# A change to a kernel

A Trainium2 kernel in Tile for eight cores. Each change is traced through the code before it is run; then its result is given, and at the end why.

## The inputs

From the reference program:

~~~python
kernel_name = 'mk_seq_preln_d1_jaxref_r4_06a885'
_drawn_inputs = setup_float32
def setup_float32(seed: int=0):
    np.random.seed(seed)
    _w = jnp.asarray
    def _L0_attn_setup():
        import jax, jax.numpy as jnp
        import numpy as np
        D_MODEL = 256
        H = 4
        DK = 128
        DV = 64
        EPS = 1e-05
        SCALE = DK ** (-0.5)
        def _delta_rule(q, k, v, beta):
            b = q.shape[0]
            qt = jnp.moveaxis(q, 1, 0)
            kt = jnp.moveaxis(k, 1, 0)
            vt = jnp.moveaxis(v, 1, 0)
            bt = jnp.moveaxis(beta, 1, 0)
            S0 = jnp.zeros((b, H, DK, DV), q.dtype)
            def step(S, inp):
                q_t, k_t, v_t, b_t = inp
                pred = jnp.einsum('bhk,bhkv->bhv', k_t, S)
                delta = (v_t - pred) * b_t[..., None]
                S = S + k_t[..., :, None] * delta[..., None, :]
                o_t = jnp.einsum('bhk,bhkv->bhv', q_t, S)
                return (S, o_t)
            _, o = jax.lax.scan(step, S0, (qt, kt, vt, bt))
            return jnp.moveaxis(o, 0, 1)
        key = jax.random.key(0)
        ks = jax.random.split(key, 8)
        w = lambda k, i, o: jax.random.normal(k, (i, o), jnp.float32) * 2.0 ** (-2.5) * (6.0 / (i + o)) ** 0.5 * 2
        return {'x': jax.random.normal(ks[0], (2, 1024, D_MODEL), jnp.float32), 'Wq': w(ks[1], D_MODEL, H * DK), 'Wk': w(ks[2], D_MODEL, H * DK), 'Wv': w(ks[3], D_MODEL, H * DV), 'Wb': w(ks[4], D_MODEL, H), 'Wg': w(ks[5], D_MODEL, H * DV), 'Wo': w(ks[6], H * DV, D_MODEL), 'norm_w': jnp.ones((DV,), jnp.float32)}
    _L0_attn_in = _L0_attn_setup()
    def _L0_ffn_setup():
        import jax, jax.numpy as jnp
        import numpy as np
        B, S, D, E, K = (4, 512, 256, 8, 2)
        H = 4 * D
        key = jax.random.key(0)
        k0, k1, k2, k3 = jax.random.split(key, 4)
        x = jax.random.normal(k0, (B, S, D), dtype=jnp.float32)
        router_w = jax.random.normal(k1, (E, D), dtype=jnp.float32) * 0.02
        w1 = jax.random.normal(k2, (E, H, D), dtype=jnp.float32) * 0.02
        w2 = jax.random.normal(k3, (E, D, H), dtype=jnp.float32) * 0.02
        return {'x': x, 'router_w': router_w, 'w1': w1, 'w2': w2}
    _L0_ffn_in = _L0_ffn_setup()
    _d = {'L0_attn_x': _L0_attn_in['x'], 'L0_attn_Wq': _L0_attn_in['Wq'], 'L0_attn_Wk': _L0_attn_in['Wk'], 'L0_attn_Wv': _L0_attn_in['Wv'], 'L0_attn_Wb': _L0_attn_in['Wb'], 'L0_attn_Wg': _L0_attn_in['Wg'], 'L0_attn_Wo': _L0_attn_in['Wo'], 'L0_attn_norm_w': _L0_attn_in['norm_w'], 'L0_ffn_router_w': _L0_ffn_in['router_w'], 'L0_ffn_w1': _L0_ffn_in['w1'], 'L0_ffn_w2': _L0_ffn_in['w2']}
    _x0 = _d['L0_attn_x']
    _d['L0_attn_x'] = jax.random.normal(jax.random.fold_in(jax.random.key(0), 1), (8, 512, 256), dtype=_x0.dtype)
    del _x0
    return _d
def setup_float32(seed=0):
    import zlib
    import numpy as np
    out = dict(_drawn_inputs(seed))
    spreads = {'L0_attn_norm_w': (1.0, 0.2)}
    factors = {}
    for name, (base, spread) in spreads.items():
        noise = np.random.default_rng([zlib.crc32(name.encode()), seed]).standard_normal(out[name].shape)
        drawn = base * np.exp(spread * noise) if base else spread * noise
        out[name] = jnp.asarray(drawn.astype(out[name].dtype))
    for name, factor in factors.items():
        out[name] = (out[name] * factor).astype(out[name].dtype)
    return out
def setup_inputs():
    return {k: jnp.asarray(v).astype(jnp.bfloat16) for k, v in setup_float32(0).items()}
~~~

## The kernel

This version passes the check below. Parts that the changes do not touch are left out, as marked.

~~~python
import numpy as np
import concourse.bass as bass
import concourse.tile as tile
from concourse import mybir
from concourse.kernels.custom_comms.operand import DstId, remote_transfer
from concourse.libnrt import PhysicalAddress, get_dma_mask_from_physical, logical_to_physical_core_id
BF = mybir.dt.bfloat16
F32 = mybir.dt.float32
F16 = mybir.dt.float16
U16 = mybir.dt.uint16
U32 = mybir.dt.uint32
I32 = mybir.dt.int32
ACT = mybir.ActivationFunctionType
OP = mybir.AluOpType
AX = mybir.AxisListType
H, DK, DV, E, CAP = 4, 128, 64, 8, 96
NCH = 4
NS = E * CAP // 128
NHF = 2
NXI = 4
NARM = 256
NEX = 3
S0 = NEX * CAP // 128
def input_shard_spec():
    return {"L0_attn_x": (("core_a", "core_b", "hbm"), None, None)}
class Sched:
    def __init__(self, banks):
        self.free = {}
        self.done = {}
        self.banks = [(0.0, b) for b in banks]
        self.ready = []
        self.parked = {}
        self.seq = 0
        self.now = 0.0
    def add(self, gen, prio=0.0, t=0.0, lag=0.0):
        self.ready.append([t, prio, self.seq, gen, None, 0, lag])
        self.seq += 1
    def sig(self, key, extra=0.0):
        self.done[key] = self.now + extra
    def give(self, bank):
        self.banks.append((self.now, bank))
        self.cur[5] = 0
    def start(self, g):
        t, req = g[0], g[4]
        if req is None:
            return t, None
        kind = req[0]
        if kind == "wait":
            for k in req[1]:
                if k not in self.done:
                    return None, None
                t = max(t, self.done[k])
            return t, None
        if kind in ("bank", "PEB"):
            if len(self.banks) <= (2 if g[1] >= 1 else 0):
                return None, None
            b = min(self.banks)
            t = max(t, b[0])
            return (t if kind == "bank" else max(t, self.free.get("PE", 0.0))), b
        if kind == "any":
            best = None
            for e, d in req[1].items():
                s = max(t, self.free.get(e, 0.0))
                if best is None or s + d < best[0]:
                    best = (s + d, s, e, d)
            return best[1], best
        return max(t, self.free.get(kind, 0.0)), None
    slack = .08
    def pe(self, t):
        return 1.0 if t < 16.0 else .65
    def engine(self, req, x):
        if req is None or req[0] in ("wait", "bank"):
            return None, 0.0
        if req[0] == "any":
            return x[2], x[3]
        return ("PE" if req[0] == "PEB" else req[0]), req[1]
    def run(self):
        while self.ready:
            cand = []
            for g in self.ready:
                s, x = self.start(g)
                if s is None:
                    continue
                e, d = self.engine(g[4], x)
                p = min(g[1], 0.0) if g[5] else g[1]
                cand.append(((max(s, g[0] + p) + g[6], g[1], g[2]), g, s, x, e, d))
            assert cand, "stuck"
            best = min(cand, key=lambda c: c[0])
            if best[4]:
                fit = [h for h in cand if h[4] == best[4] and h[2] + h[5] <= best[2] + self.slack]
                if fit:
                    best = min(fit, key=lambda c: c[0])
            _, g, s, x, _, _ = best
            req, send = g[4], None
            if req is not None:
                if req[0] in ("bank", "PEB"):
                    self.banks.remove(x)
                    send = x[1]
                    g[0] = s
                    if req[0] == "PEB":
                        g[5] = 1
                        d = req[1] * self.pe(s)
                        self.free["PE"] = s + d
                        g[0] = s + d + (0.2 if len(req) < 3 else req[2])
                elif req[0] == "wait":
                    g[0] = s
                else:
                    e, d = (x[2], x[3]) if req[0] == "any" else (req[0], req[1] * (self.pe(s) if req[0] == "PE" else 1.0))
                    self.free[e] = s + d
                    g[0] = s + d + (0.2 if len(req) < 3 else req[2])
                    send = e
            self.now = g[0]
            self.cur = g
            try:
                g[4] = g[3].send(send)
            except StopIteration:
                self.ready.remove(g)
def _consts():
    import ml_dtypes
    r = np.arange(128)
    bf = lambda a: np.asarray(a, np.float32).astype(ml_dtypes.bfloat16).view(np.uint16)
    cols = [np.eye(128)]
    f = [np.broadcast_to(np.arange(16), (128, 16)), r[:, None] + 128 * np.arange(4)[None, :],
         np.broadcast_to(CAP * np.arange(1, E + 1), (128, E)), np.full((128, 1), 1e-5), np.full((128, 1), 1e-12),
         np.full((128, 1), -0.5)]
    f32 = np.ascontiguousarray(np.concatenate(f, 1).astype(np.float32)).view(np.uint16)
    first = np.ascontiguousarray(np.concatenate([bf(np.eye(128)), f32], 1))
    cols = [(r[None, :] >= r[:, None]), (r[None, :] > r[:, None]), np.ones((128, 128))]
    for s in (1, 2, 4, 8, 16, 32, 64):
        blk = r // s
        ev = r[(blk % 2) == 0]
        cols.append(blk[:, None] == (ev // s)[None, :] + 1)
    od = r[(r % 2) == 1]
    cols.append(r[:, None] == od[None, :] - 1)
    cols.append(np.broadcast_to(CAP * np.arange(E) / 128, (128, E)))
    tok = np.broadcast_to(np.arange(512), (128, 512)).astype(np.float16).view(np.uint16)
    second = np.ascontiguousarray(np.concatenate([bf(np.concatenate(cols, 1)), tok], 1))
    return first, second
def kernel(tc, ins, outs):
    nc = tc.nc
    x, out = ins["L0_attn_x"], outs[0]
    can, cbn = _consts()
    cad = nc.inline_tensor(can, name="catab")
    cbd = nc.inline_tensor(cbn, name="cbtab")
    with tc.manual_schedule(), tc.tile_pool(name="cst", bufs=1) as cst, tc.tile_pool(name="big", bufs=1) as big, \
            tc.tile_pool(name="wk", bufs=4) as wk, tc.tile_pool(name="dr", bufs=1, space=bass.MemoryType.DRAM) as dr, \
            tc.tile_pool(name="ps", bufs=1, space=bass.MemoryType.PSUM) as ps:
        xt = big.tile([128, NCH, 256], BF, name="xt")
        xr = x[0].rearrange("(c p) d -> p c d", p=128)
        ca = cst.tile([128, can.shape[1]], U16, name="ca")
        c16 = cst.tile([128, cbn.shape[1]], U16, name="c16")
        wkt = big.tile([128, 2, 512], BF, name="wkt")
        wqt = big.tile([128, 2, 512], BF, name="wqt")
        wvg = big.tile([128, 2, 512], BF, name="wvg")
        wbt = big.tile([128, 2, 4], BF, name="wbt")
        wot = big.tile([128, 2, 256], BF, name="wot")
        rwt = big.tile([8, 256], BF, name="rwt")
        nwt = big.tile([128, 1], BF, name="nwt")
        kp = lambda w: w[:, :].rearrange("(k p) n -> p k n", p=128)
        nw2 = ins["L0_attn_norm_w"][:].rearrange("(p o) -> p o", o=1)
        nc.sync.dma_start(xt[:, 0], xr[:, 0])
        nc.scalar.dma_start(xt[:, 1:4], xr[:, 1:4])
        nc.sync.dma_start(ca[:], cad[:, :])
        nc.scalar.add_instruction(mybir.InstLoadActFuncSet(
            name=nc.get_next_instruction_name(), engine=mybir.EngineType.Activation, ins=[], outs=[], act_func_set_id=6))
        nc.sync.dma_start(wkt[:], kp(ins["L0_attn_Wk"]))
        nc.sync.dma_start(wbt[:], kp(ins["L0_attn_Wb"]))
        nc.sync.dma_start(c16[:], cbd[:, :])
        nc.sync.dma_start(wqt[:], kp(ins["L0_attn_Wq"]))
        nc.sync.dma_start(wvg[:, :, 0:256], kp(ins["L0_attn_Wv"]))
        nc.sync.dma_start(wvg[:, :, 256:512], kp(ins["L0_attn_Wg"]))
        nc.sync.dma_start(wot[:], kp(ins["L0_attn_Wo"]))
        nc.sync.dma_start(rwt[:], ins["L0_ffn_router_w"][:, :])
        nc.sync.dma_start(nwt[0:64], nw2)
        nc.sync.dma_start(nwt[64:128], nw2)
        w1T = [big.tile([128, 2, 1024], BF, name=f"w1T{e}") for e in range(E)]
        w2T = [big.tile([128, 8, 256], BF, name=f"w2T{e}") for e in range(E)]
        for e in range(E):
            nc.sync.dma_start_transpose(w1T[e][:], ins["L0_ffn_w1"][e])
            nc.sync.dma_start_transpose(w2T[e][:], ins["L0_ffn_w2"][e])
        ident = ca[:, 0:128].bitcast(BF)
        cf = ca[:, 128:].bitcast(F32)
        iota8, iotah, tokc, capn, eps5, eps12 = cf[:, 0:8], cf[:, 0:NS], cf[:, 16:20], cf[:, 20:28], cf[:, 28:29], cf[:, 29:30]
        mhalf = cf[:, 30:31]
        cb = c16[:].bitcast(BF)
        causal, triu, ones = (cb[:, i * 128:(i + 1) * 128] for i in range(3))
        maskc = {s: c16[:, 384 + 64 * i:448 + 64 * i] for i, s in enumerate((1, 2, 4, 8, 16, 32, 64))}
        mask1t = c16[:, 832:896]
        capb = cb[:, 896:904]
        iotat = c16[:, 904:1416].bitcast(F16)
        iota16 = iotat[:, 0:128]
        x1 = big.tile([128, NCH, 256], F32, name="x1")
        xd = [dr.tile([256, 256], BF, name=f"xd{i}") for i in range(2)]
        tki = [big.tile([128, NS], U32, name=f"tki{i}") for i in range(2)]
        sw = [big.tile([128, 2, NS], F32, name=f"sw{i}") for i in range(2)]
        x2T = big.tile([128, 2, 512], BF, name="x2T")
        oh = big.tile([128, NCH, 2, 8], BF, name="oh")
        fl = big.tile([128, NCH, 8], F32, name="fl")
        e8 = big.tile([128, NCH, 8], F32, name="e8")
        Z = big.tile([128, NCH], F32, name="Z")
        xhi = big.tile([128, NCH, 256], BF, name="xhi")
        mine = xhi
        xlo = big.tile([128, NCH, 256], BF, name="xlo")
        x2n = [big.tile([128, 256], BF, name=f"x2n{c}") for c in range(NCH)]
        Ag = big.tile([128, 2, NEX, CAP], BF, name="Ag")
        yT = [big.tile([128, 2, NS * 128], BF, name=f"yT{i}") for i in range(2)]
        every = big.tile([128, 7, NCH, 256], BF, name="every")
        xgT = [big.tile([128, 2, NS * 128], BF, name=f"xgT{i}") for i in range(2)]
        wv = big.tile([128, NCH, 2], F32, name="wv")
        cnt = big.tile([128, 1], I32, name="cnt")
        cnf = big.tile([128, 2], F32, name="cnf")
        xg = [[big.tile([128, 256], BF, name=f"xg{i}_{s}") if s >= (0 if i else S0) else None for s in range(NS)] for i in range(2)]
        sc = Sched([f"P{i}" for i in range(8)])
        BANK = ("bank",)
        W = lambda *k: ("wait", k)
        ANY = lambda a, v: ("any", {"ACT": a, "DVE": v})
        def pst(b, shape, name, dt=F32):
            return ps.tile(shape, dt, tag=b, bufs=1, name=name)
        def wt(shape, dt, name, bufs=4):
            return wk.tile(shape, dt, tag=name, bufs=bufs, name=name)
        def copy(e, dst, src):
            (nc.scalar.copy if e == "ACT" else nc.vector.tensor_copy)(dst, src)
        def ln(src, dst, tag, pool=False):
            st, mv, l = wt([128, 6], F32, tag + "st"), wt([128, 2], F32, tag + "mv"), wt([128, 1], F32, tag + "l")
            yield "DVE", .34
            nc.vector.bn_stats(st[:], src)
            yield "DVE", .07
            nc.vector.bn_aggr(mv[:], st[:])
            if pool:
                yield "POOL", .75
                nc.gpsimd.tensor_scalar(l[:], mv[:, 1:2], 1.0, 1e-5, OP.mult, OP.add)
                nc.gpsimd.tensor_tensor(l[:], l[:], mhalf, OP.pow)
            else:
                yield "ACT", .14
                nc.scalar.activation(l[:], mv[:, 1:2], ACT.Ln, bias=eps5)
                yield "ACT", .14
                nc.scalar.activation(l[:], l[:], ACT.Exp, scale=-0.5)
            yield "DVE", .3
            nc.vector.tensor_scalar(dst, src, mv[:, 0:1], l[:], OP.subtract, OP.mult)
        at_cm = tc.tile_pool(name="at", bufs=1)
        at = at_cm.__enter__()
        xnT = at.tile([128, 2, 512], BF, name="xnT")
        qT = at.tile([128, H, 512], BF, name="qT")
        kn = at.tile([128, NCH, 512], BF, name="kn")
        vt = at.tile([128, NCH, 256], BF, name="vt")
        gate = at.tile([128, NCH, 256], BF, name="gate")
        per = lambda n, k=NCH: [at.tile([128, H, 128], BF, name=f"{n}{c}") for c in range(k)]
        kT, Pm, Nt, WT, Dm, DT = (per(n) for n in ("kT", "Pm", "Nt", "WT", "D", "DT"))
        LV = (2, 4, 8, 16, 32, 64)
        XI = {(s, g): at.tile([128, 2, H, 128], BF, tag=f"L{g}{i}", name=f"XI{s}_{g}") for g in range(2) for i, s in enumerate(LV)}
        rwT = at.tile([128, 2, 8], BF, name="rwT")
        l1 = at.tile([128, NCH, H], F32, name="l1")
        sv = at.tile([128, NCH, H], F32, name="sv")
        sk = at.tile([128, NCH, H], F32, name="sk")
        ss = at.tile([128, NCH, H], F32, name="ss")
        oss = at.tile([128, NCH, H], F32, name="oss")
        idb = ident.unsqueeze(1).to_broadcast([128, H, 128])
        def g_pool():
            yield W("ca")
            for g in range(2):
                for c in (2 * g, 2 * g + 1):
                    yield "POOL", .55, 0.0
                    nc.gpsimd.tensor_copy(Dm[c][:], idb)
                    yield "POOL", .55, 0.0
                    nc.gpsimd.tensor_copy(DT[c][:], idb)
                    sc.sig(("D", c), .2)
                for s in LV:
                    for b in range(2):
                        yield "POOL", .55, 0.0
                        nc.gpsimd.tensor_copy(XI[s, g][:, b], idb)
                        sc.sig(("XI", s, 2 * g + b), .2)
            for k in range(2):
                yield "POOL", .9
                nc.gpsimd.tensor_scalar(wot[:, k], wot[:, k], nwt[:], None, OP.mult)
            sc.sig("wo")
        def g_ln(c):
            yield W(f"x{c}")
            xn = wt([128, 256], BF, "xn")
            yield from ln(xt[:, c], xn[:], "a")
            b = yield "PEB", .21
            pt = pst(b, [128, 2, 128], "pt", BF)
            for k in range(2):
                nc.tensor.transpose(pt[:, k], xn[:, k * 128:k * 128 + 128], ident)
            yield "DVE", .2
            nc.vector.tensor_copy(xnT[:, :, c * 128:c * 128 + 128], pt[:])
            sc.give(b)
            sc.sig(("xnT", c))
        def g_beta():
            yield W("wb", *[("xnT", c) for c in range(NCH)])
            b = yield "PEB", .2
            psB = pst(b, [128, NCH, H], "psB")
            for c in range(NCH):
                for k in range(2):
                    nc.tensor.matmul(psB[:, c], xnT[:, k, c * 128:c * 128 + 128], wbt[:, k], start=k == 0, stop=k == 1)
            yield "DVE", .08
            nc.vector.tensor_scalar(l1[:], psB[:], -1.0, 44.0, OP.mult, OP.min)
            sc.give(b)
            yield "ACT", .14
            nc.scalar.activation(l1[:], l1[:], ACT.Exp)
            yield "ACT", .14
            nc.scalar.activation(l1[:], l1[:], ACT.Ln, bias=1.0)
            sc.sig("l1")
            yield "ACT", .14
            nc.scalar.activation(sv[:], l1[:], ACT.Exp, scale=-0.5)
            sc.sig("sv")
        def halves(ap, s, odd):
            return ap.rearrange("p h (b two s) -> p h b two s", two=2, s=s)[:, :, :, odd, :]
        def halves2(ap, s, odd):
            return ap.rearrange("p (b two s) -> p b two s", two=2, s=s)[:, :, odd, :]
        def mk(m, s):
            return m.rearrange("p (b s) -> p b s", s=s).unsqueeze(1).to_broadcast([128, H, 64 // s, s])
        def cmp_(ap, s):
            return ap.rearrange("p h (b s) -> p h b s", s=s)
        def g_k(c):
            cs = slice(c * 128, c * 128 + 128)
            yield W("wk", ("xnT", c))
            b = yield "PEB", .85
            pk = pst(b, [128, H, 128], "pk")
            for k in range(2):
                nc.tensor.matmul(pk[:].rearrange("p h d -> p (h d)"), xnT[:, k, cs], wkt[:, k], start=k == 0, stop=k == 1)
            sq = wt([128, 128], BF, "sq", 1)
            for h in range(H):
                e = yield "any", {"ACT": .25, "DVE": .37}, (0.0 if h < H - 1 else .2)
                if e == "ACT":
                    nc.scalar.activation(sq[:], pk[:, h], ACT.Square, scale=DK ** -0.5, accum_out=ss[:, c, h:h + 1])
                else:
                    st6, mv2 = wt([128, 6], F32, "st6", 2), wt([128, 2], F32, "mv2", 2)
                    nc.vector.bn_stats(st6[:], pk[:, h])
                    nc.vector.bn_aggr(mv2[:], st6[:])
                    nc.vector.scalar_tensor_tensor(ss[:, c, h:h + 1], mv2[:, 0:1], mv2[:, 0:1], mv2[:, 1:2], OP.mult, OP.add)
            yield "ACT", .14
            nc.scalar.activation(sk[:, c], ss[:, c], ACT.Ln, bias=eps12, scale=float(DK))
            yield W("l1")
            yield "DVE", .07
            nc.vector.tensor_add(sk[:, c], sk[:, c], l1[:, c])
            yield "ACT", .14
            nc.scalar.activation(sk[:, c], sk[:, c], ACT.Exp, scale=-0.5)
            e = yield ANY(1.0, .6)
            if e == "ACT":
                for h in range(H):
                    nc.scalar.mul(kn[:, c, h * 128:h * 128 + 128], pk[:, h], sk[:, c, h:h + 1])
            else:
                nc.vector.tensor_tensor(kn[:, c].rearrange("p (h d) -> p h d", h=H), pk[:],
                                        sk[:, c].unsqueeze(2).to_broadcast([128, H, 128]), OP.mult)
            sc.give(b)
            b = yield "PEB", .43
            pt = pst(b, [128, H, 128], "pkt", BF)
            for h in range(H):
                nc.tensor.transpose(pt[:, h], kn[:, c, h * 128:h * 128 + 128], ident)
            yield "DVE", .33
            nc.vector.tensor_copy(kT[c][:], pt[:])
            sc.give(b)
            sc.sig(("kT", c))
            b = yield "PEB", .43
            pg = pst(b, [128, H, 128], "pg")
            for h in range(H):
                nc.tensor.matmul(pg[:, h], kT[c][:, h], kT[c][:, h])
            yield "ACT", .48
            nc.scalar.mul(Nt[c][:], pg[:], -1.0)
            sc.give(b)
            yield W(("D", c), "cb")
            yield "DVE", .34, 0.0
            nc.vector.copy_predicated(halves(Dm[c][:], 1, 0), mk(maskc[1], 1), halves(Nt[c][:], 1, 0))
            yield "DVE", .34
            nc.vector.copy_predicated(halves(DT[c][:], 1, 1), mk(mask1t, 1), halves(Nt[c][:], 1, 1))
            if c > 1:
                sc.cur[6] = .3
            for s in LV:
                xi = XI[s, c // 2][:, c % 2]
                b = yield "PEB", .21
                px = pst(b, [128, H, 64], "px")
                for h in range(H):
                    nc.tensor.matmul(px[:, h], Nt[c][:, h], halves2(Dm[c][:, h], s, 0))
                yield W(("XI", s, c))
                yield "DVE", .34
                nc.vector.copy_predicated(halves(xi, s, 0), mk(maskc[s], s), cmp_(px[:], s))
                sc.give(b)
                if s != 2:
                    yield W(("lD", c, s // 2, 1))
                for odd in ((0, 1) if s != 64 else (1,)):
                    b = yield "PEB", .21, .2
                    pd = pst(b, [128, H, 64], f"pd{odd}")
                    for h in range(H):
                        if odd:
                            nc.tensor.matmul(pd[:, h], xi[:, h], halves2(DT[c][:, h], s, 1))
                        else:
                            nc.tensor.matmul(pd[:, h], DT[c][:, h], halves2(xi[:, h], s, 0))
                    sc.add(g_lev(c, s, odd, b, pd), .01 * c, sc.now, lag=0.0 if c < 2 else .3)
                yield W(("lD", c, s, 0 if s != 64 else 1))
            sc.sig(("T", c))
            if c:
                b = yield "PEB", .43
                pw = pst(b, [128, H, 128], "pw")
                for h in range(H):
                    nc.tensor.matmul(pw[:, h], kn[:, c, h * 128:h * 128 + 128], DT[c][:, h])
                yield "ACT", .48
                nc.scalar.mul(WT[c][:], pw[:], -1.0)
                sc.give(b)
                sc.sig(("WT", c))
        def g_lev(c, s, odd, b, pd):
            e = yield ANY(.26, .33)
            copy(e, halves((DT if odd else Dm)[c][:], s, odd), cmp_(pd[:], s))
            sc.give(b)
            sc.sig(("lD", c, s, odd))
        def g_v(c):
            cs = slice(c * 128, c * 128 + 128)
            yield W("wv", "sv", ("xnT", c))
            if c > 1:
                yield W("gelu")
            b = yield "PEB", .85
            pv = pst(b, [128, 512], "pv")
            for k in range(2):
                nc.tensor.matmul(pv[:], xnT[:, k, cs], wvg[:, k], start=k == 0, stop=k == 1)
            yield "DVE", .34
            nc.vector.tensor_tensor(vt[:, c].rearrange("p (h d) -> p h d", h=H), pv[:, 0:256].rearrange("p (h d) -> p h d", h=H),
                                    sv[:, c].unsqueeze(2).to_broadcast([128, H, 64]), OP.mult)
            sc.sig(("vt", c))
            if c > 1:
                sg = wt([128, 256], BF, "sg")
                yield "ACT", .26
                nc.scalar.activation(sg[:], pv[:, 256:512], ACT.Tanh, scale=0.5)
                yield "DVE", .34
                nc.vector.scalar_tensor_tensor(gate[:, c], sg[:], 1.0, pv[:, 256:512], OP.add, OP.mult)
                sc.give(b)
            else:
                gs, eg = wt([128, 256], F32, "gs", 2), wt([128, 256], F32, "eg", 2)
                e = yield ANY(.26, .33)
                copy(e, gs[:], pv[:, 256:512])
                sc.give(b)
                yield "ACT", .31
                nc.scalar.activation(eg[:], gs[:], ACT.Exp, scale=-1.0)
                yield "POOL", .81
                nc.gpsimd.tensor_scalar(eg[:], eg[:], 1e19, None, OP.min)
                yield "ACT", .31
                nc.scalar.activation(eg[:], eg[:], ACT.Ln, bias=1.0)
                sg = wt([128, 256], BF, "sg")
                yield "ACT", .31
                nc.scalar.activation(sg[:], eg[:], ACT.Exp, scale=-1.0)
                yield "DVE", .34
                nc.vector.tensor_tensor(gate[:, c], gs[:], sg[:], OP.mult)
            sc.sig(("gate", c))
        def g_q(h):
            yield W("wq", *[("xnT", c) for c in range(NCH)])
            b = yield "PEB", .85
            pq = pst(b, [128, 512], "pq")
            for k in range(2):
                nc.tensor.matmul(pq[:], wqt[:, k, h * 128:h * 128 + 128], xnT[:, k], start=k == 0, stop=k == 1)
            e = yield ANY(.48, .6)
            if e == "ACT":
                nc.scalar.mul(qT[:, h], pq[:], DK ** -0.5)
            else:
                nc.vector.tensor_scalar(qT[:, h], pq[:], DK ** -0.5, None, OP.mult)
            sc.give(b)
            sc.sig(("q", h))
        def g_p(c):
            cs = slice(c * 128, c * 128 + 128)
            yield W(("kT", c), *[("q", h) for h in range(H)])
            b = yield "PEB", .43
            pp = pst(b, [128, H, 128], "pp")
            for h in range(H):
                nc.tensor.matmul(pp[:, h], kT[c][:, h], qT[:, h, cs])
            yield "DVE", .6
            nc.vector.tensor_tensor(Pm[c][:], pp[:], causal.unsqueeze(1).to_broadcast([128, H, 128]), OP.mult)
            sc.give(b)
            sc.sig(("P", c))
        def g_rw():
            yield W("rw")
            b = yield "PEB", .1
            pr = pst(b, [128, 2, 8], "prw", BF)
            for k in range(2):
                nc.tensor.transpose(pr[:, k], rwt[:, k * 128:k * 128 + 128], ident[0:8, 0:8])
            yield "DVE", .07
            nc.vector.tensor_copy(rwT[:], pr[:])
            sc.give(b)
            sc.sig("rwT")
        st = {}
        def g_chain():
            Sb = None
            acc = None
            for c in range(NCH):
                cs = slice(c * 128, c * 128 + 128)
                yield W(("T", c), ("vt", c))
                if c == 0:
                    bs = st["bs"] = yield BANK
                b = yield BANK
                st["po", c] = b, pst(b, [128, 2, H, 64], "ch")
                ch = st["po", c][1]
                yield "PE", .21
                for h in range(H):
                    nc.tensor.matmul(ch[:, 0, h], DT[c][:, h], vt[:, c, h * 64:h * 64 + 64], start=h == 0, stop=c == 0, skip_group_check=True)
                if c:
                    yield W(("WT", c), "Sb")
                    yield "PE", .21
                    for h in range(H):
                        nc.tensor.matmul(ch[:, 0, h], WT[c][:, h], Sb[:, h], start=False, stop=True, skip_group_check=True)
                dl = wt([128, H, 64], BF, "dl")
                yield "ACT", .26
                nc.scalar.copy(dl[:], ch[:, 0])
                if acc is None:
                    acc = st["S"] = pst(bs, [128, 512], "pS")
                    pS = acc[:, 0:256].rearrange("p (h d) -> p h d", h=H)
                Sp = Sb
                if c < NCH - 1:
                    yield "PE", .21
                    for h in range(H):
                        nc.tensor.matmul(pS[:, h], kn[:, c, h * 128:h * 128 + 128], dl[:, h], start=c == 0 and h == 0, stop=c == NCH - 2,
                                         skip_group_check=True)
                    Sb = wt([128, H, 64], BF, "Sb")
                    yield "DVE", .33
                    nc.vector.tensor_copy(Sb[:], pS)
                    sc.sig("Sb")
                    if c == NCH - 2:
                        sc.give(bs)
                yield W(("P", c))
                yield "PE", .42
                if c:
                    for h in range(H):
                        nc.tensor.matmul(ch[:, 1, h], qT[:, h, cs], Sp[:, h], start=False, stop=False, skip_group_check=True)
                for h in range(H):
                    nc.tensor.matmul(ch[:, 1, h], Pm[c][:, h], dl[:, h], start=False, stop=True, skip_group_check=True)
                sc.sig(("po", c))
        def g_post(c):
            cs = slice(c * 128, c * 128 + 128)
            yield W(("po", c), ("gate", c), "wo", "rwT")
            b, ch = st["po", c]
            po = ch[:, 1]
            osq = wt([128, 64], BF, "osq", 1)
            yield "ACT", .79
            for h in range(H):
# ... lines 530 to 535 left out
            else:
                yield "POOL", .8
                nc.gpsimd.tensor_scalar(oss[:, c], oss[:, c], 4.0 / DV, 4e-5, OP.mult, OP.add)
                nc.gpsimd.tensor_tensor(oss[:, c], oss[:, c], mhalf.to_broadcast([128, H]), OP.pow)
            og = wt([128, H * 64], BF, "og")
            if c != 1:
                yield "POOL", .7
# ... lines 543 to 554 left out
            for k in range(2):
                nc.tensor.transpose(pt[:, k], og[:, k * 128:k * 128 + 128], ident)
            ogT = wt([128, 2, 128], BF, "ogT")
            e = yield ANY(.26, .2)
            copy(e, ogT[:], pt[:])
# ... lines 560 to 579 left out
            for k in range(2):
                nc.tensor.matmul(pl[:, 0:8], x2T[:, k, cs], rwT[:, k], start=k == 0, stop=k == 1)
            mx, ix = wt([128, 8], F32, "mx"), wt([128, 8], U16, "ix")
            yield "DVE", .08
            nc.vector.max(mx[:], pl[:, 0:8])
            yield "DVE", .08
            nc.vector.max_index(ix[:], mx[:], pl[:, 0:8])
# ... lines 587 to 591 left out
            if c < 2:
                nm = wt([128, 1], F32, "nm")
                yield "DVE", .07
                nc.vector.tensor_scalar(nm[:], mx[:, 0:1], -1.0, None, OP.mult)
                yield "ACT", .3
                nc.scalar.activation(e8[:, c], mx[:], ACT.Exp, bias=nm[:], accum_out=Z[:, c:c + 1])
            else:
                nm, t8, d8 = wt([128, 1], F32, "nm"), wt([128, 8], F32, "t8", 2), wt([128, 8], F32, "d8", 2)
                yield "DVE", .07
                nc.vector.tensor_scalar(nm[:], mx[:, 0:1], -0.5, None, OP.mult)
# ... lines 602 to 609 left out
        def g_hilo(c):
            yield W(("pa", c))
            b, pa = st["pa", c]
            yield "ACT", .26
            nc.scalar.copy(x1[:, c], pa[:])
            sc.give(b)
            yield "POOL", .35
            nc.gpsimd.tensor_copy(xhi[:, c], x1[:, c])
            yield "POOL", .62
            nc.gpsimd.tensor_tensor(xlo[:, c], x1[:, c], xhi[:, c], OP.subtract)
            sc.sig(("hilo", c))
        def g_sw():
            yield W(("e8", 0), ("e8", 1), *[("gate", c) for c in range(2)], *[("kT", c) for c in range(NCH)])
            yield "ACT", 1.3
            nc.scalar.add_instruction(mybir.InstLoadActFuncSet(
                name=nc.get_next_instruction_name(), engine=mybir.EngineType.Activation, ins=[], outs=[], act_func_set_id=10))
            sc.sig("gelu")
        def g_route(hf):
# ... lines 628 to 641 left out
            if hf == 0:
                sel = wt([128, n, NEX], F32, "sel", 1)
                yield "DVE", .08, 0.0
                nc.vector.tensor_add(sel[:], oh[:, cr, 0, 0:NEX], oh[:, cr, 1, 0:NEX])
# ... lines 646 to 653 left out
            nc.vector.tensor_tensor(fl[:, cr], pr, capn.unsqueeze(1).to_broadcast([128, n, 8]), OP.is_ge)
            rb = wt([128, n, 8], F32, "rb", 2)
            yield "DVE", .08
            nc.vector.scalar_tensor_tensor(rb[:], fl[:, cr], 8192.0, pr, OP.mult, OP.add)
            yield "DVE", .08, 0.0
            nc.vector.tensor_reduce(cnf[:, hf:hf + 1], pR[:, n], AX.X, OP.max)
            sc.give(b)
            tmp, slot = wt([128, n, 2, 8], F32, "tmp", 2), wt([128, n, 2], F32, "slot", 2)
            hi, lo = wt([128, n, 2], I32, "hi", 2), wt([128, n, 2], F32, "lo", 2)
            yield "DVE", .1
            nc.vector.tensor_tensor(tmp[:], oh[:, cr], rb[:].unsqueeze(2).to_broadcast([128, n, 2, 8]), OP.mult)
# ... lines 665 to 669 left out
            nc.vector.scalar_tensor_tensor(lo[:], hi[:], -128.0, slot[:], OP.mult, OP.add)
            Lo, Hi, HV = wt([128, n, 2, 128], F16, "Lo", 2), wt([128, n, 2, NS], F32, "Hi", 2), wt([128, n, 2, 2, NS], F16, "HV", 2)
            yield "DVE", .1, 0.0
            nc.vector.tensor_tensor(Hi[:], hi[:].unsqueeze(3).to_broadcast([128, n, 2, NS]),
# ... lines 674 to 700 left out
            if hf:
                yield "DVE", .08
                nc.vector.tensor_reduce(cnt[:], cnf[:], AX.X, OP.max)
                sc.sig("cnt")
        def g_load():
            yield W("cnt", ("y", 0, E - 1))
            yield "ACT", .4
            yield "DVE", .4
            yield "PE", .4
            st["worst"] = nc.values_load(cnt[0:1, 0:1], engines=[mybir.EngineType.PE, mybir.EngineType.Activation, mybir.EngineType.DVE],
                                         min_val=0, max_val=512)
        def g_mg():
            bs, xp = [], []
            yield W(("A", 1))
            for e in range(0, NEX, 2):
                bs.append((yield BANK))
            for c in range(2):
                yield W(("A", c))
                for e in range(NEX):
                    yield "PE", .25, (0.0 if c == 0 else .2)
                    if e % 2 == 0 and len(xp) <= e // 2:
                        xp.append(pst(bs[e // 2], [128, 2, 2, CAP], f"xp{e}"))
                    for k in range(2):
                        nc.tensor.matmul(xp[e // 2][:, e % 2, k], x2n[c][:, k * 128:k * 128 + 128], Ag[:, c, e], start=c + e % 2 + k == 0, stop=c == 1,
# ... lines 725 to 740 left out
        for c in range(NCH):
            sc.add(g_k(c), .01 * c, lag=.4 if c > 1 else 0.0)
        for c in range(NCH):
            sc.add(g_v(c), 1.5 + .3 * c, lag=.9 if c > 1 else .3)
        for h in range(H):
            sc.add(g_q(h), 5.0, lag=.2)
        for c in range(NCH):
            sc.add(g_p(c), 1.0 + .5 * c, lag=.9 if c > 1 else .1)
        sc.add(g_rw(), 1.0)
        sc.add(g_chain(), -.5)
        for c in range(NCH):
            sc.add(g_post(c), -.4 + .1 * c if c < 2 else .1, lag=.1 if c > 1 else 0.0)
            sc.add(g_hilo(c), .3)
        sc.add(g_sw(), .1)
# ... lines 755 to 758 left out
        if True:
            Pts = {}
            pO = {}
            def g_gather(hf, s):
                yield W(("tki", hf))
                yield "POOL", .96, 2.2
                b = yield "PEB", .2
                pt = pst(b, [128, 2, 128], "pxg", BF)
                for k in range(2):
                    nc.tensor.transpose(pt[:, k], xg[hf][s][:, k * 128:k * 128 + 128], ident)
                e = yield ANY(.26, .2)
                f = 0 if hf else max(0, NEX * CAP - s * 128)
                copy(e, xgT[hf][:, :, s * 128 + f:s * 128 + 128], pt[:, :, f:128])
                sc.give(b)
                sc.sig(("xg", hf, s))
            def g_pt(hf):
                yield W(("sw", hf))
                for s in range(NS):
                    yield "DVE", .2, 0.0
                    if s % 4 == 0:
                        Pts[hf, s // 4] = at.tile([128, 4, 256], BF, tag=f"L{hf}{3 + s // 4}", name=f"Pt{hf}{s // 4}")
                    nc.vector.tensor_scalar(Pts[hf, s // 4][:, s % 4], iotat[:, 0:256], sw[hf][:, 0, s:s + 1], sw[hf][:, 1, s:s + 1], OP.is_equal, OP.mult)
                    sc.sig(("Pt", hf, s), .2)
            def g_exp(hf, e):
# ... lines 783 to 789 left out
                hT = at.tile([128, 8, CAP], BF, tag=f"L0{i % 3}", name="hT")
                for g in ((0, 1, 2, 3), (4, 5, 6, 7)):
                    b = yield "PEB", .32, 0.0
                    ph = pst(b, [128, 4, CAP], "ph")
                    for j, ht in enumerate(g):
                        if j == 2:
                            yield "PE", .32, 0.0
                        for k in range(2):
                            nc.tensor.matmul(ph[:, j], w1T[e][:, k, ht * 128:ht * 128 + 128], xgT[hf][:, k, es], start=k == 0, stop=k == 1)
# ... lines 799 to 803 left out
                for d in range(2):
                    if d:
                        yield "PE", .64
                    for ht in range(8):
                        nc.tensor.matmul(py[:, d], w2T[e][:, ht, d * 128:d * 128 + 128], hT[:, ht], start=ht == 0, stop=ht == 7)
# ... lines 809 to 813 left out
            def g_gelu(hf, e, g, b, ph, hT):
                yield W("gelu")
                yield "ACT", .4
                nc.scalar.activation(hT[:, g[0]:g[-1] + 1], ph[:, 0:len(g)], ACT.Gelu)
                sc.give(b)
                sc.sig(("h", hf, e, g[0]))
            def g_seed(hf):
                yield W(("hilo", 2 * hf), ("hilo", 2 * hf + 1), ("y", hf, 0))
                b = yield BANK
                yield "PE", .81, 0.0
                pO[hf] = pst(b, [128, 2, 256], f"pO{hf}")
                for c in range(2):
                    nc.tensor.matmul(pO[hf][:, c], ident, xhi[:, 2 * hf + c], start=c == 0, stop=False, skip_group_check=True)
                    nc.tensor.matmul(pO[hf][:, c], ident, xlo[:, 2 * hf + c], start=False, stop=False, skip_group_check=True)
                sc.sig(("seed", hf))
            def g_tr(hf, s):
                yield W(*[("y", hf, e) for e in range(s * 128 // CAP, min(E, -(-(s + 1) * 128 // CAP)))])
                b = yield "PEB", .2
                pt = pst(b, [128, 2, 128], "pyt", BF)
                for k in range(2):
                    nc.tensor.transpose(pt[:, k], yT[hf][:, k, s * 128:s * 128 + 128], ident)
                ys = wk.tile([128, 256], BF, tag="ys", name="ys")
                st["ys", hf, s] = ys
                e = yield ANY(.26, .2)
                copy(e, ys[:], pt[:].rearrange("p k d -> p (k d)"))
                sc.give(b)
                sc.sig(("ys", hf, s))
            def g_comb(hf):
                yield W(("seed", hf))
                for s in range(NS):
                    yield W(("Pt", hf, s), ("ys", hf, s))
                    yield "PE", .41, (0.2 if s == NS - 1 else 0.0)
                    for c in range(2):
                        nc.tensor.matmul(pO[hf][:, c], Pts[hf, s // 4][:, s % 4, c * 128:c * 128 + 128], st["ys", hf, s][:], start=False, stop=s == NS - 1, skip_group_check=True)
                sc.sig(("fin", hf))
            for hf in range(2):
# ... lines 850 to 852 left out
                for e in range(E):
                    sc.add(g_exp(hf, e), .3 + .05 * e, lag=1.1)
                sc.add(g_seed(hf), .5, lag=.2)
                for q in range(NS):
                    sc.add(g_tr(hf, q), -.1)
                sc.add(g_comb(hf), -.05)
            sc.run()
            with tc.If(st["worst"] > CAP):
                wo = big.tile([128, NCH, 2, 8], F32, name="wo")
                wov = big.tile([128, NCH, 8], F32, name="wov")
                hds = [at.tile([128, 2, 512], BF, tag=t, name=f"hd{t}") for t in ("L10", "L11", "L12", "L15")]
# ... lines 864 to 871 left out
                sA, sB, sC, sD, sE = (tc.alloc_semaphore(f"ovf{i}") for i in range(5))
# ... lines 873 to 925 left out
~~~

## The check

Each version is built for the chip and then run in the instruction-level simulator with its race detector on. The run must end, and the outputs must be finite and agree with the reference within bounds. A version can fail by a data race, a semaphore race, a deadlock, NaN or inf, wrong values, a read of memory that it has not written, or a refusal by the build. The simulator fills memory that was never written with NaN and refuses most reads of bytes that still belong to an earlier tile. Tile gives a tile its slot at its first write; tiles of one tag take their slots in the order in which the code first writes them, while other ready work may be reordered; a deadlock over slots is found when the kernel is built.

## Change 1, to the kernel above

~~~diff
--- before.py
+++ after.py
@@ -82,8 +82,11 @@
                 if s is None:
                     continue
                 e, d = self.engine(g[4], x)
+                if e == "PE":
+                    d *= self.pe(s)
                 p = min(g[1], 0.0) if g[5] else g[1]
-                cand.append(((max(s, g[0] + p) + g[6], g[1], g[2]), g, s, x, e, d))
+                lag = g[6] * max(0.0, 1.0 - (s - g[0]) / 3.0) if g[6] < 1.0 else g[6]
+                cand.append(((max(s, g[0] + p) + lag, g[1], g[2]), g, s, x, e, d))
             assert cand, "stuck"
             best = min(cand, key=lambda c: c[0])
             if best[4]:
@@ -318,10 +321,10 @@
             pk = pst(b, [128, H, 128], "pk")
             for k in range(2):
                 nc.tensor.matmul(pk[:].rearrange("p h d -> p (h d)"), xnT[:, k, cs], wkt[:, k], start=k == 0, stop=k == 1)
-            sq = wt([128, 128], BF, "sq", 1)
             for h in range(H):
                 e = yield "any", {"ACT": .25, "DVE": .37}, (0.0 if h < H - 1 else .2)
                 if e == "ACT":
+                    sq = wt([128, 128], BF, "sq", 2)
                     nc.scalar.activation(sq[:], pk[:, h], ACT.Square, scale=DK ** -0.5, accum_out=ss[:, c, h:h + 1])
                 else:
                     st6, mv2 = wt([128, 6], F32, "st6", 2), wt([128, 2], F32, "mv2", 2)
~~~

### Trace

1. The hunks, in order.
   - `Sched.run`: for a candidate whose engine is "PE", `d *= self.pe(s)`. This touches only the local `d` and the tuple stored in `cand`.
   - `Sched.run`: `lag` replaces `g[6]` in the sort key. It decays with `s - g[0]` over 3.0 when `g[6] < 1.0`.
   - `g_k`: the tile `sq`, tag "sq", [128, 128] BF, moves from one allocation per chunk with bufs 1 to one per ACT head with bufs 2.

2. Is the scaled `d` used twice? The tuple's last two entries are unpacked as `_, g, s, x, _, _ = best`, so the scaled `d` is dropped. For "PEB" the code recomputes `d = req[1] * self.pe(s)`; for the rest `e, d = ... req[1] * (self.pe(s) if req[0] == "PE" else 1.0)`. The scaled value is read only in `h[2] + h[5] <= best[2] + self.slack`. A PE request of .85 at s = 20 is now judged as .5525, so more fillers fit. `engine` returns `None, 0.0` for waits, and `e == "PE"` is then false. An "any" request does not hold PE. No type fault is possible here.

3. Can the decayed lag break the sort or starve a generator? With g[6] = .4, s - g[0] = 0 gives .4; 1.5 gives .2; 3.0 or more gives 0. `start` returns t ≥ g[0] on every path, so the factor lies in 0 to 1. For a bare `add` with req None, s = t = g[0], and the lag is whole. `g_exp` with lag=1.1 takes the else branch unchanged. The key stays (float, prio, seq) with unique seq, so `min` never compares generators. `sc.cur[6] = .3` still writes a float.

4. Does the new order keep data dependencies? The scheduler decides the order in which instructions are emitted, and Tile derives the semaphores from that order. One hazard is a consumer emitted ahead of its producer. Producers are keyed by `sig`, and a wait returns `None` until `k not in self.done` is false for all keys. The signal is set after the emission of the write: `sc.sig(("kT", c))` follows the copy into kT, `sc.sig(("lD", c, s, odd))` follows the copy into D or DT. The lag cannot bypass this.
   One unguarded pair to test: g_k reads `DT[c]` for the s=4 level's even product; it is preceded by `W(("lD", c, s // 2, 1))`, which closes it. The `px` product reads Dm, guarded by the end wait `("lD", c, s, 0)` of the previous trip.

5. Could reordering exhaust the banks and reach `assert cand, "stuck"`? `start` refuses a bank when `len(self.banks) <= (2 if g[1] >= 1 else 0)`. Long holders include g_chain's `bs` and one `ch` per chunk, g_post's `pa`, the seeds and g_mg. g_chain takes `ch` for c after `W(("T", c), ("vt", c))` and then needs `("WT", c)`, which g_k emits after taking another bank. Holders in g_chain number at most bs plus up to four `ch`, and g_post c frees earlier ones. g_v at c > 1 first waits on "gelu" before taking its bank, so it holds none while stalled; "gelu" comes from g_sw, which needs e8 of 0 and 1. The chain cannot reach c = 2 before `("vt", 2)`, so chunks 0 and 1 hold at most three banks meanwhile. g_lev's banks are released by ACT or DVE work with no wait. g_k holds `pk` across `W("l1")`: four such banks at most, while g_beta needs one, leaving four of eight; g_k(c) needs xnT, and "l1" needs all four, whose `g_ln` banks are short. `px` is held across `W(("XI", s, c))`, signalled by bankless g_pool. Late, two seeds and g_mg's two banks remain. Parts of g_post and g_mg are left out, so their exact release points are not visible.

6. PSUM slots: each bank is tag `P{i}`, bufs 1. Tiles of one tag take their slots in the order of their first writes; `give` comes after the last emitted reader, and in the scheduled generators a new `pst` follows a removal from `self.banks`. g_chain allocates `pS` late, at `acc is None`, but `bs` is reserved from its yield. Order of tile calls and first writes thus agrees.

7. Now `sq`. Before: one tile per chunk, first written by whichever ACT head comes first. With four g_k interleaved on bufs 1, chunk 1's first write could land between chunk 0's heads: chunk 0's tile would still await a later write while chunk 1's needed the slot. Now each tile is created directly before its sole accessor, `nc.scalar.activation(sq[:], ...)`, with no yield between, so its release follows that one instruction. The first ACT head takes one slot, the next ACT head the other, a third waits on an earlier instruction on the same ACT queue, which completes. On a DVE head no `sq` exists, and nothing reads `sq` elsewhere; `osq` is another tag. Growth is 256 bytes per partition, and bufs for "sq" is 2 at its only call site.

8. ScalarE operands are unchanged: PSUM in, SBUF bf16 out, `accum_out=ss[:, c, h:h + 1]`. `ss` columns stay distinct per head.

9. Ring tags such as "Sb", "dl", "og" with bufs 4, or "st6" with bufs 2, may see new interleavings. "st6"/"mv2" are allocated and consumed within one step. "Sb" has three allocations in all. at-tags `L0{i % 3}` reuse XI slots; XI2_0, XI4_0 and XI8_0 finish their accessors in g_k(0), g_k(1), whose results precede the routing that feeds g_exp. `Pts` reuse L03, L04, L13 and L14 follows `("sw", hf)`, which depends on routing of that half's chunks.

10. No certain fault was found. The riskiest new access is the reordered use of banks and shared tags; `if k not in self.done` with signals after emission, and `self.banks.remove(x)`, close it. What remains is a stuck schedule or a slot cycle in left-out parts. The forecast is a pass.

Verdict before the run: it passes the check (chance of passing: 86 in 100).

### Result

The version passed the check.

## Why change 1 passed

A near version deadlocked:

~~~text
concourse.bass_interp.DeadlockException: Deadlock detected!
Tile sq_356 (needed by I-377, InstActivation from kernel.py::328) is waiting for a slot of tag 'sq' (without tag= or offset=, a tile's tag is its name) of pool 'wk' (bufs=1); all of that tag's slots are held by sq_342.
If the tiles on a line above must be live at the same time, raise bufs= for their tag or give some of them another tag.
Core 0, ins I-387, InstActivation from kernel.py::328 deadlocked waiting for instruction I-377, InstActivation from kernel.py::328 to start in instruction I-387
[cut]
~~~

From that version to this one:

~~~diff
--- before.py
+++ after.py
@@ -322,8 +322,8 @@
             for k in range(2):
                 nc.tensor.matmul(pk[:].rearrange("p h d -> p (h d)"), xnT[:, k, cs], wkt[:, k], start=k == 0, stop=k == 1)
-            sq = wt([128, 128], BF, "sq", 1)
             for h in range(H):
                 e = yield "any", {"ACT": .25, "DVE": .37}, (0.0 if h < H - 1 else .2)
                 if e == "ACT":
+                    sq = wt([128, 128], BF, "sq", 2)
                     nc.scalar.activation(sq[:], pk[:, h], ACT.Square, scale=DK ** -0.5, accum_out=ss[:, c, h:h + 1])
                 else:
~~~

The place most easily broken is the scratch tile `sq` in `g_k`. Four `g_k` generators interleave at every `yield`, and the first hunk's two changes (scaled `d`, decaying `lag`) can change that interleaving.

In the near version one `sq` is made per chunk, ahead of the head loop, in a tag of one slot, and its writes are spread over yields. A second chunk's square can then be emitted between two squares of the first chunk. The message fits: `sq_356`, needed by I-377, waits for the slot held by `sq_342`, and I-387 on the same source line waits for I-377. Likely I-387 is a later square into `sq_342`: the slot cannot be freed before I-387, and I-387 stands behind I-377 in ScalarE's written order, which `tc.manual_schedule()` keeps.

The passing version makes `sq = wt([128, 128], BF, "sq", 2)` inside `if e == "ACT":`, right before its only access, with no yield between. Each tile then has one accessor, so no tile of the tag is needed after a later one's first write. By this reasoning the placement alone breaks the cycle; neither the new placement with one slot nor two slots around the old placement was run.

The deciding rule has two parts: that a slot is taken at a tile's first write is in the check's text, and that it is freed only after the tile's last access is Tile's release rule, which the message fits; the ScalarE order comes from `tc.manual_schedule()`.

On a chip. No chip run of this version is shown, and a pass in the simulator leaves that open.

The trace in hindsight. Step 7 decided it: it names the interleaving of two chunks on a one-slot tag and closes it with creation directly before the sole access.

Step 9's "XI2_0, XI4_0 and XI8_0 finish their accessors in g_k(0), g_k(1)" recounts: `L0{i % 3}` names L00, L01 and L02, which are the tags of those three tiles. Its "'Sb' has three allocations in all" also recounts: c = 0, 1, 2.

Step 5 left the bank count open, resting on left-out parts of g_post and g_mg; step 9 leaned on the unprinted start of g_exp. The pass settles that neither a stuck schedule nor a slot cycle arises in this build.

To carry over. When a change reorders interleaved generators, check each one-slot scratch tile whose accesses span a yield: another generator's first write can fall between them in the written order that `tc.manual_schedule()` keeps.
